# Adjacency-biased 128-head graph attention followed by hyperbolic graph convolution layers

A Trainium2 kernel in Tile, and a series of changes to it. Each change is traced through the code, then its result is given.

The first phase projects queries, keys and values into DRAM tiles, and a bound test picks one of two attention paths. The fast path walks 7 column chunks of at most 476, 32 groups of four heads and 13 pairs of key tiles; each pair is seeded into PSUM with adjacency minus a per-column bound, receives score matmuls, is exponentiated into `e0` to `e3` and is multiplied by the values into `po`. One half of `e0` in some pairs is computed on VectorE by `hand_exp`, a few instructions per pair. Meanwhile steps planned in `behind` transpose 128-row blocks of `adj` (class `Square`) for the next chunk, store them to `adjT` and write shifted copies to `adjS`. The printed loop fixes issue order, tracked dependences between tiles supply the waits, and later phases aggregate over `adjT`.

## The inputs

The reference program's inputs, by name, type and shape:

~~~text
x: float32 [3327, 128]
adj: float32 [3327, 3327]
L0_gnn_Wq: float32 [1024, 128]
L0_gnn_Wk: float32 [1024, 128]
L0_gnn_Wv: float32 [1024, 128]
L0_gnn_Wo: float32 [128, 1024]
L1_gnn_embed: float32 [128, 128]
L1_gnn_layer: float32 [256, 128]
L1_gnn_embed_bias: float32 [128]
L1_gnn_layer_bias: float32 [128]
L2_gnn_weight: float32 [128, 128]
L2_gnn_bias: float32 [128]
L3_gnn_W_in: float32 [128, 128]
L3_gnn_W_out: float32 [128, 128]
~~~

## The kernel

This version passes the check below. Parts that the changes do not touch are left out, as marked.

~~~python
from collections import deque
from contextlib import ExitStack
import concourse.bass as bass
import concourse.tile as tile
from concourse import mybir
from concourse._compat import with_exitstack
from concourse.bass import ds
from concourse.masks import make_identity
F32 = mybir.dt.float32
F32R = mybir.dt.float32r
I32 = mybir.dt.int32
AF = mybir.ActivationFunctionType
ALU = mybir.AluOpType
AX = mybir.AxisListType
PSUM = bass.MemoryType.PSUM
DRAM = bass.MemoryType.DRAM
P = 128
N = 3327
D = 128
H = 8
HD = D * H
NT = 26
NP = NT * P
NQ = NT // 2
KW = NP // 4
HEADS = D
GN = HEADS * N
GP = GN + 4 * P
NC = 7
CW = 476
AW = 19 * NT
NG = HEADS // 4
HALF_SCALE = 0.5 * D ** -0.5
BOUND_MAX = 10.0
NOTHING = -1.0e30
EXP_C = (753.2197875976562, 522.0919799804688, 180.93934631347656, 41.8090705871582, 7.287807941436768)
EXP_LAST = 0.0013276338577270508
EXP_BITS = 117 + 0.3594970703125
LOG2_E2 = 2.8853900817779268
EXP_LEAST = -110.0
ROUNDER = 12582912.0
LN_EPS = 1e-5
# ... lines 43 to 47 left out
def rows_of(t):
    return P - 1 if t == NT - 1 else P
def tiles_of(b):
    return range(4 * b, min(4 * b + 4, NT))
def pieces(m):
    return [(0, 112), (112, m)] if m == P - 1 else [(0, m)]
def width_of(c):
    return min(CW, N + 1 - c * CW)
def squares_of(c):
    return 0 if c < 0 else -(-min(CW * (c + 1), NP) // P)
@with_exitstack
def gnn_kernel(ctx: ExitStack, tc: tile.TileContext, x, adj, Wq, Wk, Wv, Wo, embed, layer,
               embed_bias, layer_bias, weight, bias, W_in, W_out, out):
    nc = tc.nc
    dram = ctx.enter_context(tc.tile_pool(name="dram", bufs=1, space=DRAM))
    const = ctx.enter_context(tc.tile_pool(name="const", bufs=1))
    ident = const.tile([P, P], F32, name="ident")
    make_identity(nc, ident)
    adjT = dram.tile([NP, NP], F32, name="adjT")
    by_tile = adjT.rearrange("(p t) n -> t p n", t=NT)
    adjS = dram.tile([NP, NP], F32, name="adjS")
    shifted_by_tile = adjS.rearrange("(p t) n -> t p n", t=NT)
    v_d = dram.tile([NP, HD], F32, name="v_d")
    n2_d = {s: dram.tile([GP], F32, name=f"n2{s}_d") for s in "qk"}
    kraw_d = dram.tile([H, GP], F32, name="kraw_d")
    qS_d = dram.tile([2, H, GP], F32, name="qS_d")
    kS_d = dram.tile([2, H, HEADS, NP], F32, name="kS_d")
    oT_d = dram.tile([H + 1, GP], F32, name="oT_d")
    rowmax_d = dram.tile([4, NP], F32, name="rowmax_d")
    bound_d = dram.tile([NP], F32, name="bound_d")
    shift_d = dram.tile([HEADS, NP], F32, name="shift_d")
    bmax = const.tile([P, NT], F32, name="bmax")
    def load_x(pool):
        xs = pool.tile([P, NT, D], F32, name="xs")
        nc.vector.memset(xs[96:P, NT - 1, :], 0.0)
        for p0, p1 in pieces(P - 1):
            nc.sync.dma_start(xs[p0:p1], x[p0 * NT:p1 * NT].rearrange("(p t) d -> p t d", t=NT))
        nc.sync.dma_start(xs[P - 1:P, 0:NT - 1, :],
                          x[(P - 1) * NT:N].rearrange("(p t) d -> p t d", p=1))
        return xs
    copies = [0]
    def evac(o, i, scale=None):
        copies[0] += 1
        if copies[0] % 2:
            if scale is None:
                nc.scalar.copy(o, i)
            else:
                nc.scalar.activation(o, i, AF.Copy, scale=scale)
        elif scale is None:
            nc.vector.tensor_copy(o, i)
        else:
            nc.vector.tensor_scalar(o, i, scale, None, op0=ALU.mult)
    def over_d(s):
        return s.unsqueeze(2).to_broadcast([P, NT, D])
    def over_t(v):
        return v.unsqueeze(1).to_broadcast([P, NT, D])
    class Small:
        def __init__(self, pool, pre):
            self.pool, self.pre, self.n = pool, pre, 0
        def new(self):
            self.n += 1
            return self.pool.tile([P, NT], F32, name=f"{self.pre}{self.n}")
        def tt(self, a, b, op):
            o = self.new()
            nc.vector.tensor_tensor(o, a, b, op=op)
            return o
        def mul(self, a, b):
            return self.tt(a, b, ALU.mult)
        def add(self, a, b):
            return self.tt(a, b, ALU.add)
        def ts(self, a, s1, op0, s2=None, op1=None):
            o = self.new()
            if op1 is None:
                nc.vector.tensor_scalar(o, a, s1, None, op0=op0)
            else:
                nc.vector.tensor_scalar(o, a, s1, s2, op0=op0, op1=op1)
            return o
        def recip(self, a):
            o = self.new()
            nc.vector.reciprocal(o, a)
            return o
        def div(self, a, b):
            return self.mul(a, self.recip(b))
        def act(self, a, f, scale=1.0):
            o = self.new()
            nc.scalar.activation(o, a, f, scale=scale)
            return o
        def fused(self, a, s, op0, b, op1):
            o = self.new()
            nc.vector.scalar_tensor_tensor(o, a, s, b, op0=op0, op1=op1)
            return o
        def sqrt(self, a):
            v = self.ts(a, 1e-30, ALU.max)
            s = self.act(v, AF.Sqrt, 0.25)
            return self.fused(self.div(v, s), 0.25, ALU.mult, s, ALU.add)
        def artanh(self, a, top):
            v = self.ts(a, top, ALU.min)
            v2 = self.mul(v, v)
            r = self.fused(v, 1.0, ALU.add, self.recip(self.ts(v, -1.0, ALU.mult, 1.0, ALU.add)), ALU.mult)
            g = self.act(r, AF.Ln)
            s = self.ts(v2, 1.0 / 13.0, ALU.mult)
            for k in (11.0, 9.0, 7.0, 5.0, 3.0):
                s = self.fused(s, 1.0 / k, ALU.add, v2, ALU.mult)
            s = self.fused(s, 1.0, ALU.add, v, ALU.mult)
            small = self.ts(v, 0.25, ALU.is_lt)
            d = self.fused(g, -0.5, ALU.mult, s, ALU.add)
            return self.fused(g, 0.5, ALU.mult, self.mul(small, d), ALU.add)
    def sumsq(sm, a, tmp):
        nc.scalar.activation(tmp, a, AF.Square)
        o = sm.new()
        nc.vector.tensor_reduce(o, tmp, axis=AX.X, op=ALU.add)
        return o
    def normed(sm, xs, h, tmp):
        s = sm.new()
        nc.vector.tensor_reduce(s, xs, axis=AX.X, op=ALU.add)
        mean = sm.ts(s, 1.0 / D, ALU.mult)
        nc.vector.tensor_tensor(h, xs, over_d(mean), op=ALU.subtract)
        var = sm.ts(sumsq(sm, h, tmp), 1.0 / D, ALU.mult, LN_EPS, ALU.add)
        r = sm.recip(sm.sqrt(var))
        nc.vector.tensor_tensor(h, h, over_d(r), op=ALU.mult)
        nc.vector.tensor_scalar(h, h, 0.0, None, op0=ALU.max)
    def transposed(psum, src, dst):
        for c in range(7):
            ps = psum.tile([P, 4, P], F32, name="ps_t")
            ts = tiles_of(c)
            for t in ts:
                nc.tensor.transpose(ps[:, t - 4 * c, :], src[:, t, :], ident)
            evac(dst[:, ts[0] * P:(ts[-1] + 1) * P],
                 ps[:, :len(ts), :].rearrange("p a b -> p (a b)"))
    def weight_T(pool, psum, w, name, order=None, scale=None):
        k = w.shape[0] // P
        raw = pool.tile([P, k, P], F32, name="w_raw", bufs=2)
        nc.sync.dma_start(raw, w.rearrange("(k p) d -> p k d", p=P))
        wt = pool.tile([P, k * P], F32, name=name)
        for k0 in range(0, k, 4):
            m = min(4, k - k0)
            ps = psum.tile([P, 4, P], F32, name="ps_t")
# ... lines 185 to 187 left out
            if order == "by element":
                i0, n = k0 * P // H, m * P // H
                evac(wt.rearrange("f (e i) -> f i e", e=H)[:, i0:i0 + n, :],
                     full.rearrange("f (i e) -> f i e", e=H), scale)
            else:
                evac(wt[:, k0 * P:(k0 + m) * P], full, scale)
        return wt
    def places(tensor, t0, nt, n_el, offset=0):
        return bass.AP(tensor=tensor.tensor, offset=tensor.offset + offset + t0 * P,
                       ap=[[NT * P, P], [GP, n_el], [1, nt * P]])
    class Square:
        def __init__(self, pool, s, small=None):
            self.pool, self.s = pool, s
            self.small = small or pool
            self.rm = self.small.tile([P, 4], F32, name=f"rm{s % 4}")
        def load(self, j):
            if j == 0:
                self.cols = self.pool.tile([P, NT, P], F32, name="cols")
            self.rows = self.pool.tile([P, KW], F32, name="rows")
            n0 = self.s * P + 32 * j
            m = min(32, N - n0)
            if m < 32:
                nc.gpsimd.memset(self.rows, 0.0)
            for i in range(4):
                w = KW - (i == 3)
                nc.sync.dma_start(self.rows[32 * i:32 * i + m, :w], adj[n0:n0 + m, i * KW:i * KW + w])
            nc.gpsimd.memset(self.rows[96:P, KW - 1:KW], NOTHING)
        def turn(self, j, half):
            t0 = half * NQ
            nc.vector.transpose(self.cols[:, t0:t0 + NQ, 32 * j:32 * j + 32],
                                self.rows.rearrange("p (x t) -> p t x", t=NT)[:, t0:t0 + NQ, :])
        def largest(self, j):
            nc.vector.tensor_reduce(self.rm[:, j:j + 1], self.rows, axis=AX.X, op=ALU.max)
        def store(self, to=by_tile):
            nc.sync.dma_start(to[:, :, self.s * P:(self.s + 1) * P].rearrange("t p n -> p t n"), self.cols)
        def spread(self):
            self.on_all = self.small.tile([P, P], F32, name="on_all")
            nc.sync.dma_start(self.on_all, bound_d[self.s * P:(self.s + 1) * P].unsqueeze(0).to_broadcast([P, P]))
        def shift(self, t0, t1):
            nc.gpsimd.tensor_tensor(self.cols[:, t0:t1, :], self.cols[:, t0:t1, :],
                                    self.on_all.unsqueeze(1).to_broadcast([P, t1 - t0, P]), op=ALU.subtract)
        def gather(self):
            for i in range(4):
                nc.sync.dma_start(rowmax_d[i, self.s * P:(self.s + 1) * P].rearrange("(j x) -> x j", x=32),
                                  self.rm[32 * i:32 * i + 32, :])
        def back(self):
            self.four = self.small.tile([P, 4], F32, name=f"four{self.s % 4}")
            nc.sync.dma_start(self.four, rowmax_d[:, self.s * P:(self.s + 1) * P].rearrange("i p -> p i"))
        def finish(self):
            b = self.small.tile([P, 1], F32, name=f"b{self.s % 4}")
            nc.vector.tensor_reduce(b, self.four, axis=AX.X, op=ALU.max)
            nc.vector.tensor_tensor(b, b, bmax[:, self.s:self.s + 1], op=ALU.add)
            nc.sync.dma_start(bound_d[self.s * P:(self.s + 1) * P].unsqueeze(1), b)
    def square(pool, s, small):
        q = Square(pool, s, small)
        for j in range(4):
            q.load(j)
            q.turn(j, 0)
            q.turn(j, 1)
            q.largest(j)
        q.store()
        return q
    def head_rows(tensor):
        return bass.AP(tensor=tensor.tensor, offset=tensor.offset, ap=[[N, HEADS], [1, N]])
    with tc.tile_pool(name="a1", bufs=1) as a1, tc.tile_pool(name="a2", bufs=2) as a2, \
            tc.tile_pool(name="a4", bufs=4) as a4, tc.tile_pool(name="a_t", bufs=1) as a_t, \
            tc.tile_pool(name="a_ps", bufs=6, space=PSUM) as a_ps, \
            tc.tile_pool(name="c_ps", bufs=1, space=PSUM) as c_ps:
        xs = load_x(a1)
        w_t = {"q": weight_T(a1, a_ps, Wq, "wq", "by element", HALF_SCALE),
               "k": weight_T(a1, a_ps, Wk, "wk", "by element"), "v": weight_T(a1, a_ps, Wv, "wv")}
        h = a1.tile([P, NT, D], F32, name="h")
        tmp = a1.tile([P, NT, D], F32, name="tmp")
        hT = a1.tile([P, NP], F32, name="hT")
        normed(Small(a1, "s"), xs, h, tmp)
        transposed(a_ps, h, hT)
        ends = a1.tile([H + 1, P], F32, name="ends")
# ... lines 265 to 267 left out
        def projected(s, t, b):
            ps = a_ps.tile([P, 4 * P], F32, name="ps_t")
            nc.tensor.matmul(ps, hT[:, t * P:(t + 1) * P], w_t[s][:, b * 512:(b + 1) * 512], start=True, stop=True)
            return ps
        bounds = []
        for t0 in range(0, NT, 2):
            for s in "kq":
                st = {i: a2.tile([P, H, 2 * P], F32R if s == "q" else F32, name=f"st_{s}{i}")
                      for i in range(2 if s == "q" else 1)}
                n2 = a2.tile([P, 2, P], F32, name=f"n2{s}")
                for i in range(2):
                    t = t0 + i
                    sq = a4.tile([P, H, P], F32, name="sq")
# ... lines 281 to 302 left out
        def bound_scores():
            kn = tmp.rearrange("p t d -> p (t d)")
            nc.sync.dma_start(kn[:, :N], head_rows(n2_d["k"]))
            km2 = a1.tile([P, 1], F32, name="km2")
# ... lines 307 to 311 left out
            b2 = a1.tile([P, NT], F32, name="b2")
            for b in range(7):
                ts = tiles_of(b)
                ps = a_ps.tile([P, 4, P], F32, name="ps_t")
# ... lines 316 to 322 left out
            fm = a1.tile([P, 1], F32, name="fm")
            nc.vector.tensor_reduce(fm, bmax, axis=AX.X, op=ALU.max)
            ps = c_ps.tile([P, P], F32, name="ps_k")
            nc.tensor.transpose(ps[:1, :], fm, ident)
            fm1 = a1.tile([1, 1], F32, name="fm1")
            nc.vector.tensor_reduce(fm1, ps[:1, :], axis=AX.X, op=ALU.max)
            wide = const.tile([1, 1], I32, name="wide")
            nc.vector.tensor_scalar(wide, fm1, BOUND_MAX, None, op0=ALU.is_gt)
            return wide
        def k_halves(e):
            raw = a2.tile([P, NP], F32, name="st_q0")
# ... lines 334 to 336 left out
            for r in range(2):
                hi = a2.tile([P, NQ, P], F32R, name="st_k0")
                lo = a2.tile([P, NQ, P], F32R, name="st_q1")
# ... lines 340 to 345 left out
        for t0 in range(0, NT, 2):
# ... lines 347 to 350 left out
            sv = a2.tile([P, 2, HD], F32, name="st_v")
# ... lines 352 to 356 left out
    with tc.tile_pool(name="d1", bufs=1) as d1, tc.tile_pool(name="d2", bufs=2) as d2, \
            tc.tile_pool(name="d_ps", bufs=2, space=PSUM) as d_ps:
        loose = nc.values_load(wide[0:1, 0:1], min_val=0, max_val=1)
        def whole(src, w, name):
            o = d2.tile([H, 2, w], F32, name=name)
            nc.sync.dma_start(o, src.rearrange("i e n -> e i n"))
            nc.vector.tensor_tensor(o[:, 0], o[:, 0], o[:, 1], op=ALU.add)
            return o[:, 0]
        def k_of(d):
            return whole(kS_d[:, :, ds(d, 1), :].rearrange("i e a n -> i e (a n)"), NP, "kh")
        def q_of(d, c0, w, name):
            return whole(qS_d[:, :, 0:GN].rearrange("i e (d n) -> i e d n", n=N)[
                :, :, ds(d, 1), c0:c0 + w].rearrange("i e a n -> i e (a n)"), w, name)
        with tc.If(loose > 0):
            for s in range(squares_of(0), NT):
                square(d2, s, d2)
            for t in range(NT):
                m = rows_of(t)
                ar = d1.tile([P, NP], F32, name="ar")
# ... lines 376 to 378 left out
                with tc.For_i(0, HEADS, 1) as d:
                    kh = k_of(d).rearrange("e (r q p) -> e r q p", r=2, q=NQ)
                    qh = q_of(d, t * P, m, "qh")
                    mx = d2.tile([P, 8], F32, name="mx")
                    for r in range(2):
                        for b in range(4):
                            nq = min(4, NQ - 4 * b)
                            ps = d_ps.tile([P, 4, P], F32, name="ps_x")
# ... lines 387 to 389 left out
                            sc = d2.tile([P, 4, P], F32, name="sc")
# ... lines 391 to 394 left out
                    m1 = d2.tile([P, 1], F32, name="m1")
# ... lines 396 to 398 left out
            for c in range(NC):
                c0 = c * CW
                w = min(CW, N - c0)
                ac = d1.tile([P, NT, CW], F32, name="ac")
                for t in range(NT):
                    nc.sync.dma_start(ac[:, t, :w], by_tile[t, :, c0:c0 + w])
                with tc.For_i(0, HEADS, 1) as d:
                    kh = k_of(d).rearrange("e (r q p) -> e r q p", r=2, q=NQ)
                    qh = q_of(d, c0, w, "qc")
                    mb = d2.tile([P, CW], F32, name="mb")
                    nc.sync.dma_start(mb[:, :w], shift_d[ds(d, 1), c0:c0 + w].to_broadcast([P, w]))
                    vh = d2.tile([P, NT, H], F32, name="vh")
                    nc.sync.dma_start(vh.rearrange("p t e -> p (t e)"), bass.AP(
                        tensor=v_d.tensor, offset=v_d.offset,
                        ap=[[N * H, HEADS], [NT * H, P], [1, NT * H]])[ds(d, 1)].rearrange("a p x -> (a p) x"))
                    va = d2.tile([P, NT, H + 1], F32, name="va")
                    nc.vector.memset(va, 1.0)
                    nc.vector.tensor_copy(va[:, :, 0:H], vh)
                    po = d_ps.tile([P, CW], F32, name="po_x")
                    for t in range(NT):
                        m = rows_of(t)
                        s = d_ps.tile([P, 4 * P], F32, name="ps_y")
                        nc.tensor.matmul(s[:m, :w], kh[:, t % 2, t // 2, :m], qh, start=True, stop=True)
                        ex = d2.tile([P, CW], F32, name="ex")
                        nc.vector.tensor_tensor(ex[:m, :w], s[:m, :w], ac[:m, t, :w], op=ALU.add)
                        nc.vector.tensor_tensor(ex[:m, :w], ex[:m, :w], mb[:m, :w], op=ALU.subtract)
                        nc.scalar.activation(ex[:m, :w], ex[:m, :w], AF.Exp, scale=2.0)
                        nc.tensor.matmul(po[:H + 1, :w], va[:m, t, :], ex[:m, :w],
                                         start=(t == 0), stop=(t == NT - 1))
                    oh = d2.tile([H + 1, CW], F32, name="oh")
                    nc.vector.tensor_copy(oh[:, :w], po[:H + 1, :w])
                    nc.sync.dma_start(oT_heads[:, ds(d, 1), c0:c0 + w].rearrange("e a n -> e (a n)"), oh[:, :w])
    with tc.tile_pool(name="e1", bufs=1) as e1, tc.tile_pool(name="e_adj", bufs=30) as e_adj, \
            tc.tile_pool(name="e2", bufs=2) as e2, tc.tile_pool(name="e_e", bufs=1) as e_e, \
            tc.tile_pool(name="e_t", bufs=1) as e_t, tc.tile_pool(name="e_h", bufs=1) as e_h, \
            tc.tile_pool(name="e_ps", bufs=1, space=PSUM) as e_ps:
        KT = [e1.tile([P, 3, NQ * P], F32R, name=f"KT{i}") for i in range(2)]
        QS = [e1.tile([P, 4, CW], F32R, name=f"QS{i}") for i in range(2)]
        VA = [e1.tile([P, NT, 4, H + 1], F32, name=f"VA{i}") for i in range(2)]
        seen = e1.tile([P, 3], F32, name="seen")
        S = e_ps.tile([P, 7, 512], F32, name="S")
        po = e_ps.tile([P, 512], F32, name="po")
        def load_qk(c, g):
            b = (c * NG + g) % 2
            w, c0 = width_of(c), c * CW
            for j in range(4):
                d = 4 * g + j
                k0, nk = max(0, j - 1), 1 if j in (0, 3) else 2
                q_d = qS_d[:, :, d * N + c0:d * N + c0 + w].rearrange("i e n -> (i e) n")
                for r in range(2):
                    r0 = 64 * r + 32 * (1 - j % 2)
                    k_d = kS_d[:, :, d, r * NQ * P:(r + 1) * NQ * P].rearrange("i e n -> (i e) n")
                    for i in range(2):
                        nc.sync.dma_start(KT[b][r0 + 16 * i:r0 + 16 * i + 16, k0:k0 + nk, :].bitcast(F32),
                                          k_d.unsqueeze(1).to_broadcast([16, nk, NQ * P]))
                    nc.sync.dma_start(QS[b][r0:r0 + 16, j, :w].bitcast(F32), q_d)
                    for i in range(2):
                        nc.sync.dma_start(QS[b][r0 + 16 + 8 * i:r0 + 24 + 8 * i, j, :w].bitcast(F32),
                                          q_d[8 - 8 * i:16 - 8 * i])
        def negate_q(c, g):
            b, w = (c * NG + g) % 2, width_of(c)
            for j in range(3):
                for r in range(2):
                    r0 = 64 * r + 32 * (1 - j % 2)
                    nc.gpsimd.tensor_scalar(QS[b][r0:r0 + 32, j + 1, :w], QS[b][r0:r0 + 32, j, :w].bitcast(F32),
                                            -1.0, 0.0, op0=ALU.mult, op1=ALU.add)
        def load_v(c, g):
            v = e2.tile([P, 4, NT * H], F32, name="VR", bufs=1)
            nc.sync.dma_start(v, bass.AP(tensor=v_d.tensor, offset=v_d.offset + 4 * g * N * H,
                                         ap=[[NT * H, P], [N * H, 4], [1, NT * H]]))
            return v
        def spread_v(c, g, v):
            nc.gpsimd.tensor_copy(VA[(c * NG + g) % 2][:, :, :, 0:H], v.rearrange("p j (t e) -> p t j e", e=H))
        def all_here(c, g):
            return nc.gpsimd.tensor_copy(seen, KT[(c * NG + g) % 2][:, :, 0].bitcast(F32))
        def unshifted(c):
            return max(0, min(width_of(c), squares_of(0) * P - c * CW))
        def load_adj(c, t, shift):
            a = e_adj.tile([P, CW], F32, name="a")
            w, m, c0 = width_of(c), unshifted(c), c * CW
            if m:
                nc.sync.dma_start(a[:, :m], by_tile[t, :, c0:c0 + m])
                nc.gpsimd.tensor_tensor(a[:, :m], a[:, :m], shift[:, :m], op=ALU.subtract)
            if m < w:
                nc.sync.dma_start(a[:, m:w], shifted_by_tile[t, :, c0 + m:c0 + w])
            return a
        def load_shift(c):
            m = unshifted(c)
            if m == 0:
                return None
            s = e2.tile([P, CW], F32, name="shb", bufs=1)
            nc.sync.dma_start(s[:, :m], bound_d[c * CW:c * CW + m].unsqueeze(0).to_broadcast([P, m]))
            return s
        with tc.If(loose < 1), tc.manual_schedule():
            for i in range(2):
                nc.gpsimd.memset(VA[i], 1.0)
            zero = e2.tile([P, CW], F32, name="OS", bufs=1)[:32]
            nc.vector.memset(zero, 0.0)
            for i in range(2):
                nc.vector.memset(QS[i][:, 0, :].bitcast(F32), 0.0)
            for bank in [S[:, i, :] for i in range(7)] + [po]:
                nc.tensor.matmul(bank[:, :CW], zero[:, :P], zero, start=True, stop=True)
            pairs = [(c, g, q) for c in range(NC) for g in range(NG) for q in range(NQ)]
            n = len(pairs)
            adj_of, shift_of, v_of, e_of, here = {}, {}, {}, {}, {}
            by_vector = deque()
            def banks(u):
                odd = (4 - 2 * u) % 7
                return (odd + 1) % 7, odd
# ... lines 508 to 510 left out
            def touch(u, rows, x):
                of = {banks(u)[r] for r in rows}
                for y, other in touched:
                    if not of & other and x.ins.engine != y.ins.engine:
                        tc.declare_no_dep(x.ins, y.ins, reason="other banks")
                for i in of:
                    if i in last:
                        tc.add_manual_dep(x.ins, last[i].ins.name, after, reason="the same bank")
                    last[i] = x
                touched.append((x, of))
            def bank(u, r):
                return S[:, banks(u)[r], :width_of(pairs[u][0])]
            def seed(u, r):
                c, g, q = pairs[u]
                w = width_of(c)
                touch(u, [r], nc.vector.tensor_copy(bank(u, r), adj_of[c][2 * q + r][:, :w]))
            def scores(u, j):
                c, g, q = pairs[u]
                w, b = width_of(c), (c * NG + g) % 2
                for r in range(2):
                    x = nc.tensor.matmul(
                        bank(u, r), KT[b][64 * r:64 * r + 64, max(0, j - 1), q * P:(q + 1) * P],
                        QS[b][64 * r:64 * r + 64, j, :w], start=False, stop=True, skip_group_check=True)
                    if (j, q, r) == (0, 0, 0):
                        tc.add_manual_dep(x.ins, here.pop(c * NG + g).ins.name, after, reason="the loads")
                    touch(u, [r], x)
            def exps(u, j):
                w, (even, odd) = width_of(pairs[u][0]), banks(u)
                e = e_of[u, j] = e_e.tile([P, 2, CW], F32, name=f"e{j}", bufs=(5, 4, 3, 2)[j])
                hand = j == 0 and by_hand(u)
                if even > odd and not hand:
                    touch(u, (0, 1), nc.scalar.activation(e[:, :, :w], S[:, odd:even + 1, :w], AF.Exp, scale=2.0))
                    return
                for r in range(1 if hand else 2):
                    touch(u, [r], nc.scalar.activation(e[:, 1 - r, :w], bank(u, r), AF.Exp, scale=2.0))
            def by_hand(u):
                return 0 <= u < n and pairs[u][2] in (0, 4, 8)
            def hand_exp(u):
                w = width_of(pairs[u][0])
                f, whole = (e_h.tile([P, CW], F32, name=f"h{i}")[:, :w] for i in range(2))
                power, e = whole.bitcast(I32), e_of[u, 0][:, 0, :w]
                touch(u, [1], nc.vector.tensor_scalar(f, bank(u, 1), LOG2_E2, EXP_LEAST, op0=ALU.mult, op1=ALU.max))
                yield
                nc.vector.tensor_scalar(whole, f, ROUNDER, ROUNDER, op0=ALU.add, op1=ALU.subtract)
                yield
                nc.vector.tensor_tensor(f, f, whole, op=ALU.subtract)
                yield
                nc.vector.tensor_scalar(power, whole, EXP_BITS, 2.0 ** 23, op0=ALU.add, op1=ALU.mult)
                for k in (4, 3, 2, 1):
                    yield
                    nc.vector.scalar_tensor_tensor(e, f if k == 4 else e, EXP_C[k], f, op0=ALU.add, op1=ALU.mult)
                yield
                nc.vector.scalar_tensor_tensor(e, e, EXP_C[0], power.bitcast(F32), op0=ALU.add, op1=ALU.mult)
            def heads_of(u, r):
                first = (u, r)
                if by_hand(u) and r == 1:
                    first = (u + 1, 0)
                elif by_hand(u - 1):
                    first = (u, 1) if r == 0 else (u - 1, 1)
                return [first] + [(u, r)] * 3
            def values(u, r):
                c, g, q = pairs[u]
                w, k = width_of(c), c * NG + g
                for j, (v, of) in enumerate(heads_of(u, r)):
                    nc.tensor.matmul(po[32 * j:32 * j + H + 1, :w], VA[k % 2][:, 2 * pairs[v][2] + of, j, :],
                                     e_of[v, j][:, 1 - of, :w], start=(q == 0 and r == 0),
                                     stop=(q == NQ - 1 and r == 1))
            def store(u):
                c, g, q = pairs[u]
                w = width_of(c)
                o = e2.tile([P, CW], F32, name="OS", bufs=1)
                nc.vector.tensor_copy(o[:, :w], po[:, :w])
                w = min(w, N - c * CW)
                for j in range(4):
                    d = 4 * g + j
                    nc.gpsimd.dma_start(oT_d[:, d * N + c * CW:d * N + c * CW + w], o[32 * j:32 * j + H + 1, :w])
            def loads(u):
                c, g, q = pairs[u]
                k = c * NG + g
                if k + 1 < NC * NG:
                    nxt = divmod(k + 1, NG)
                    if q == 1:
                        load_qk(*nxt)
                        v_of[k + 1] = load_v(*nxt)
                    if q == 4:
                        negate_q(*nxt)
                        spread_v(*nxt, v_of.pop(k + 1))
                        here[k + 1] = all_here(*nxt)
                if c + 1 < NC and (g, q) == (0, 0):
                    plan_squares(c)
                if g == NG - 1 and c + 1 < NC:
                    if q == 0:
                        shift_of[c + 1] = load_shift(c + 1)
                        adj_of[c + 1] = []
                    while len(adj_of[c + 1]) < min(NT, 2 * q + 6):
                        adj_of[c + 1].append(load_adj(c + 1, len(adj_of[c + 1]), shift_of[c + 1]))
            behind = {}
            def plan(u, f, *a):
                behind.setdefault(u, []).append((f, a))
            def plan_squares(c):
                for k, s in enumerate(range(squares_of(c), squares_of(c + 1))):
                    sq, u = Square(e_t, s), (c * NG + 7 * k + 1) * NQ
                    for j in range(4):
                        plan(u, sq.load, j)
                        plan(u + 7, sq.turn, j, 0)
                        plan(u + 11, sq.turn, j, 1)
                        plan(u + 12, sq.largest, j)
                        u += NQ
                    for k, f in ((0, sq.gather), (3, sq.back), (7, sq.finish), (8, sq.store), (10, sq.spread)):
                        plan(u + k, f)
                    for k in range(NQ):
                        plan(u + NQ + 5 + k, sq.shift, 2 * k, 2 * k + 2)
                    plan(u + 2 * NQ + 6, sq.store, shifted_by_tile)
            v0 = load_v(0, 0)
            load_qk(0, 0)
            shift_of[0] = load_shift(0)
            negate_q(0, 0)
            spread_v(0, 0, v0)
            here[0] = all_here(0, 0)
            adj_of[0] = [load_adj(0, t, shift_of[0]) for t in range(NT)]
            def in_slot(i):
                j = -i % 4
                return (i - 3 * j) // 4, j
            for i in range(-4, 4 * n + 15):
                u, j = in_slot(i)
                if 0 <= u < n:
                    exps(u, j)
                at = i % 4
                if i == -4:
                    seed(0, 0)
                if at == 0 and by_hand(i // 4):
                    by_vector.append(hand_exp(i // 4))
                if at == 0 and by_vector:
                    for k in range(2 if by_hand(i // 4) else 3):
                        if by_vector and next(by_vector[0], True):
                            by_vector.popleft()
                if at == 0 and i > 0:
                    for f, a in behind.pop(i // 4, ()):
                        f(*a)
                if at == 1 and (i + 3) // 4 < n:
                    seed((i + 3) // 4, 1)
                u = (i - 14) // 4
                if at == 2 and 0 <= u < n and pairs[u][2] == NQ - 1:
                    store(u)
                if at == 2 and (i + 6) // 4 < n:
                    seed((i + 6) // 4, 0)
                if at % 2:
                    for k in (1, 2):
                        u, j = in_slot(i + k)
                        if 0 <= u < n:
                            scores(u, j)
                    u, r = ((i - 11) // 4, 0) if at == 3 else ((i - 13) // 4, 1)
                    if 0 <= u < n:
                        values(u, r)
                if at == 0 and 0 <= i // 4 < n:
                    loads(i // 4)
    wts = ctx.enter_context(tc.tile_pool(name="wts", bufs=1))
    xs = load_x(wts)
    ones = wts.tile([P, 1], F32, name="ones")
    nc.vector.memset(ones, 1.0)
    def on_all(v, name):
        o = wts.tile([P, D], F32, name=name)
        nc.sync.dma_start(o, v.unsqueeze(0).to_broadcast([P, D]))
        return o
    def with_product(w, b):
        tmp = wts.tile([P, D], F32, name="w_tmp")
        nc.vector.tensor_tensor(tmp, w[:, 0:D], b, op=ALU.mult)
        nc.vector.tensor_reduce(w[:, D:D + 1], tmp, axis=AX.X, op=ALU.add)
        return w
    def row_sum(name, v):
        o, tmp = wts.tile([P, 1], F32, name=name), wts.tile([P, D], F32, name="w_tmp")
        nc.vector.tensor_tensor(tmp, v, v, op=ALU.mult)
        nc.vector.tensor_reduce(o, tmp, axis=AX.X, op=ALU.add)
        return o
    def clip_of(sm, n):
        return sm.ts(sm.recip(n), L2_MAXNORM, ALU.mult, 1.0, ALU.min)
    eb, lb, hb = on_all(embed_bias, "eb"), on_all(layer_bias, "lb"), on_all(bias, "hb")
    eb2, lb2, b2 = row_sum("eb2", eb), row_sum("lb2", lb), row_sum("b2", hb)
    with tc.tile_pool(name="w0", bufs=1) as w0:
        sm = Small(w0, "s")
        b2w = sm.new()
        nc.vector.tensor_copy(b2w, b2.to_broadcast([P, NT]))
        bn = sm.ts(sm.sqrt(b2w), L2_MIN_NORM, ALU.max)
        bt = sm.act(bn, AF.Tanh)
        bc = sm.mul(sm.div(bt, bn), clip_of(sm, sm.ts(bt, L2_MIN_NORM, ALU.max)))
        nc.vector.tensor_scalar(hb, hb, bc[:, 0:1], None, op0=ALU.mult)
    hb2 = row_sum("hb2", hb)
    emb_w = wts.tile([P, D + 1], F32, name="emb_w")
    nc.sync.dma_start(emb_w[:, 0:D], embed)
    lay_w = [wts.tile([P, D + 1], F32, name=f"lay_w{i}") for i in range(2)]
# ... lines 701 to 704 left out
    w_in = wts.tile([P, D], F32, name="w_in")
    nc.sync.dma_start(w_in, W_in)
    w_out = wts.tile([P, D], F32, name="w_out")
    nc.sync.dma_start(w_out, W_out)
    w2T = wts.tile([P, D + 1], F32, name="w2T")
    degT = wts.tile([P, NT], F32, name="degT")
    nc.vector.memset(degT, 1.0)
    with tc.tile_pool(name="f1", bufs=1) as f1, tc.tile_pool(name="f2", bufs=4) as f2, \
            tc.tile_pool(name="f_ps", bufs=3, space=PSUM) as f_ps:
        w_raw = f1.tile([P, D], F32, name="w_raw")
        nc.sync.dma_start(w_raw, weight)
        ps = f_ps.tile([P, 4, P], F32, name="ps_t")
# ... lines 717 to 719 left out
        wo = f1.tile([P, HD], F32, name="wo")
        nc.sync.dma_start(wo, Wo)
        wo_e = wo.rearrange("o (i e) -> o e i", e=H)
        woT = f1.tile([P, H, P], F32, name="woT")
        for k0 in (0, 4):
            ps = f_ps.tile([P, 4, P], F32, name="ps_t")
# ... lines 726 to 728 left out
        for t0 in range(0, NT, 2):
            ot = f2.tile([P, H + 1, 2 * P], F32, name="ot")
            (nc.sync if t0 % 4 else nc.gpsimd).dma_start(ot, places(oT_d, t0, 2, H + 1))
            rc = f2.tile([P, 2 * P], F32, name="rc")
# ... lines 733 to 735 left out
            for i in range(2):
                oT = f2.tile([P, H, P], F32, name="oT")
                for k0 in (0, 4):
                    ps = f_ps.tile([P, 4, P], F32, name="ps_t")
# ... lines 740 to 742 left out
                py = f_ps.tile([P, D], F32, name="ps_y")
# ... lines 744 to 746 left out
    big = ctx.enter_context(tc.tile_pool(name="big", bufs=1))
    strips = ctx.enter_context(tc.tile_pool(name="strips", bufs=4))
    part = ctx.enter_context(tc.tile_pool(name="part", bufs=3))
    banks_u = ctx.enter_context(tc.tile_pool(name="banks_u", bufs=1, space=PSUM))
    def bank_u(i):
        return banks_u.tile([P, 4 * P], F32, name=f"pu{i}")
    turn = [0]
    def next_bank():
        turn[0] += 1
        return bank_u(turn[0] % 7)
    def arr(name, w=D):
        return big.tile([P, NT, w], F32, name=name)
    def matT(name):
        return big.tile([P, NP], F32, name=name)
    def layer_norm(sm, xs, h):
        mv = sm.pool.tile([P, NT, 2], F32, name="mv")
        for t in range(NT):
            st = part.tile([P, 6], F32, name="st", bufs=8)
            nc.vector.bn_stats(st, xs[:, t, :])
            nc.vector.bn_aggr(mv[:, t, :], st)
        r = sm.recip(sm.sqrt(sm.ts(mv[:, :, 1], LN_EPS, ALU.add)))
        off = sm.mul(sm.ts(mv[:, :, 0], -1.0, ALU.mult), r)
        for t in range(NT):
            nc.scalar.activation(h[:, t, :], xs[:, t, :], AF.Relu, scale=r[:, t:t + 1], bias=off[:, t:t + 1])
    def columns_of(c):
        ts = tiles_of(c)
        return slice(ts[0] * P, (ts[-1] + 1) * P)
    def column_squares(sm, of, dst_of=None):
        o = sm.new()
        ps = bank_u(7)
        for c in range(7):
            ts = tiles_of(c)
            src = of(c)
            sq = part.tile([P, 4 * P], F32, name="sq")
# ... lines 781 to 788 left out
    def transposed_squares(sm, h, hT):
        def of(c):
            ps = next_bank()
            ts = tiles_of(c)
            for t in ts:
                nc.tensor.transpose(ps[:, (t - ts[0]) * P:(t - ts[0] + 1) * P], h[:, t, :], ident)
            return ps[:, :len(ts) * P]
        return column_squares(sm, of, lambda c: hT[:, columns_of(c)])
    def project(lhsT, w, take):
        k = w.shape[-1]
        step = 4 * P // k
        for t0 in range(0, NT, step):
            ts = range(t0, min(t0 + step, NT))
            ps = next_bank()
            for t in ts:
                nc.tensor.matmul(ps[:, (t - t0) * k:(t - t0 + 1) * k], lhsT[:, t * P:(t + 1) * P], w,
                                 start=True, stop=True)
            take(ts, ps[:, :len(ts) * k].rearrange("p (t o) -> p t o", o=k))
    def row_squares(dst, ts, rows):
        sq = part.tile([P, 4, P], F32, name="sq")
        nc.scalar.activation(sq[:, :len(ts), :], rows, AF.Square)
        nc.vector.tensor_reduce(dst[:, ts[0]:ts[-1] + 1], sq[:, :len(ts), :], axis=AX.X, op=ALU.add)
    def add_scaled(dst, a, s, b):
        nc.vector.scalar_tensor_tensor(dst, a, s, b, op0=ALU.mult, op1=ALU.add)
    def aggregate(y, strip_of, deg=None, also=None):
        width = [min(AW, N - c * AW) for c in range(7)]
        pu = [bank_u(c) for c in range(7)]
        for t in range(NT):
            m = rows_of(t)
            s = strips.tile([P, N], F32, name="strip")
# ... lines 819 to 828 left out
    def by_tiles(pu, width, uT):
        of_tile = uT.rearrange("f (t p) -> f t p", p=P)
        nc.vector.memset(uT[:, N:NP], 0.0)
        for c, w in enumerate(width):
            p0, k = c * AW // NT, w // NT
            evac(of_tile[:, :, p0:p0 + k], pu[c][:, :k * NT].rearrange("f (p t) -> f t p", t=NT))
        k *= NT
        evac(of_tile[:, 0:w - k, P - 1], pu[6][:, k:w])
    def strip_T(t, p0, p1):
        return by_tile[t, p0:p1, 0:N]
    def strip_rows(t, p0, p1):
        return adj[p0 * NT + t:min(p1 * NT, N):NT, :]
    def ball_sum(sm, coef, aa, ab, y2, least):
        xy = sm.mul(coef, ab)
        x2 = sm.mul(sm.mul(coef, coef), aa)
        e = sm.ts(xy, 2.0, ALU.mult, 1.0, ALU.add)
        rd = sm.recip(sm.ts(sm.fused(x2, y2[:, 0:1], ALU.mult, e, ALU.add), least, ALU.max))
        na = sm.fused(e, y2[:, 0:1], ALU.add, coef, ALU.mult)
        return sm.mul(na, rd), sm.mul(sm.ts(x2, -1.0, ALU.mult, 1.0, ALU.add), rd)
    def sum_norm(sm, al, be, aa, ab, y2):
        b2 = sm.fused(be, y2[:, 0:1], ALU.mult, be, ALU.mult)
        cross = sm.mul(sm.fused(al, 2.0, ALU.mult, be, ALU.mult), ab)
        return sm.sqrt(sm.add(sm.mul(sm.mul(al, aa), al), sm.add(b2, cross)))
    with tc.tile_pool(name="g1", bufs=1) as g1:
# ... lines 853 to 859 left out
        def take_a(ts, ps):
            nc.vector.tensor_copy(a[:, ts[0]:ts[-1] + 1, :], ps)
            row_squares(aa, ts, ps[:, :, 0:D])
# ... lines 863 to 887 left out
        def take_w(ts, ps):
            for t in ts:
                add_scaled(w1[:, t, :], ps[:, t - ts[0], :], cu[:, t:t + 1], w1[:, t, :])
            row_squares(ww, ts, w1[:, ts[0]:ts[-1] + 1, 0:D])
# ... lines 892 to 899 left out
    with tc.tile_pool(name="h1", bufs=1) as h1:
# ... lines 901 to 942 left out
    with tc.tile_pool(name="i1", bufs=1) as i1:
# ... lines 944 to 948 left out
        def over_degree(g):
            pos = sm.ts(g, 0.0, ALU.is_gt)
            return sm.recip(sm.add(sm.mul(g, pos), sm.ts(pos, -1.0, ALU.mult, 1.0, ALU.add)))
        def add_projected(c, ps, lhsT, w, r):
            ts = tiles_of(c)
            for t in ts:
                nc.tensor.matmul(ps[:, (t - ts[0]) * P:(t - ts[0] + 1) * P], lhsT[:, t * P:(t + 1) * P], w,
                                 start=True, stop=True)
            for t in ts:
                add_scaled(xs[:, t, :], ps[:, (t - ts[0]) * P:(t - ts[0] + 1) * P], r[:, t:t + 1], xs[:, t, :])
# ... lines 959 to 977 left out
_INS = ["x", "adj", "L0_gnn_Wq", "L0_gnn_Wk", "L0_gnn_Wv", "L0_gnn_Wo", "L1_gnn_embed", "L1_gnn_layer",
        "L1_gnn_embed_bias", "L1_gnn_layer_bias", "L2_gnn_weight", "L2_gnn_bias", "L3_gnn_W_in",
        "L3_gnn_W_out"]
_OUTS = [((N, D), "float32")]
def kernel(**inputs):
# ... lines 983 to 989 left out
    for name in _INS:
        a = _np.ascontiguousarray(inputs[name])
        arrays[f"in_{name}_dram"] = a
        args.append(nc.dram_tensor(f"in_{name}_dram", a.shape, _mybir.dt.from_np(a.dtype),
                                   kind="ExternalInput").ap())
    for i, (shape, dtype) in enumerate(_OUTS):
        dt = _mybir.dt.from_np(_np.dtype(dtype))
        args.append(nc.dram_tensor(f"out_{i}_dram", shape, dt, kind="ExternalOutput").ap())
# ... lines 998 to 1002 left out
~~~

## The check

Each version is built for the chip and then run in the instruction-level simulator with its race detector on. The run must end, and the outputs must be finite and agree with the reference within bounds. A version can fail by a data race (a PSUM bank conflict among them), a semaphore race, a deadlock, NaN or inf, wrong values, a read of memory that it has not written, or a refusal by the build. The simulator fills memory that was never written with NaN and refuses most reads of bytes that still belong to an earlier tile. Tile gives a tile its slot at its first write; tiles of one tag take their slots in the order in which the code first writes them, while other ready work may be reordered; a deadlock over slots is found when the kernel is built.

## Change 1, to the kernel above

~~~diff
--- before.py
+++ after.py
@@ -616,11 +616,11 @@
                         plan(u + 11, sq.turn, j, 1)
                         plan(u + 12, sq.largest, j)
                         u += NQ
-                    for k, f in ((0, sq.gather), (3, sq.back), (7, sq.finish), (8, sq.store), (10, sq.spread)):
+                    for k, f in ((0, sq.store), (0, sq.gather), (3, sq.back), (7, sq.finish), (10, sq.spread)):
                         plan(u + k, f)
                     for k in range(NQ):
-                        plan(u + NQ + 5 + k, sq.shift, 2 * k, 2 * k + 2)
-                    plan(u + 2 * NQ + 6, sq.store, shifted_by_tile)
+                        plan(u + NQ + k, sq.shift, 2 * k, 2 * k + 2)
+                    plan(u + 2 * NQ + 1, sq.store, shifted_by_tile)
             v0 = load_v(0, 0)
             load_qk(0, 0)
             shift_of[0] = load_shift(0)
~~~

The change stores each square's `cols` to `adjT` eight pairs earlier, ahead of `gather`, and moves the `shift` steps and the `adjS` store five pairs earlier. Two things are to be checked: whether the `adjT` store reads `cols` after the last `turn` and before the first in-place `shift`, and whether `on_all` holds the square's finished bounds before the first `shift` subtracts it.

After the `j` loop `u` has advanced by 4 * 13, so the last piece (j = 3) was planned from u - 13: its `plan(u + 11, sq.turn, j, 1)` falls at u - 2. `behind.pop(i // 4, ())` runs pairs in ascending order. `sq.store` now stands at u and the first `sq.shift` at u + 13. Both touch `cols`, a tracked tile, so the store waits for the last `turn`, and the in-place subtraction waits for the store. `adjT` receives complete, unshifted columns, which `strip_T` needs.

`finish` at u + 7 writes 128 entries of `bound_d`; `spread` at u + 10 reads those 128 into `on_all`; `shift` reads `on_all` from u + 13 to u + 25. The Trainium skill's DMA page says that a shared queue does not order two dependent DMAs and a completion wait does; `bound_d` is a tracked tile, so that wait exists. The `adjS` store at u + 27 follows the last shift, and the next square first writes the single `cols` slot at u + 46 or later.

Verdict: it passes the check.

Result: the version passed the check.

## Change 2, to the kernel above

~~~diff
--- before.py
+++ after.py
@@ -638,17 +638,10 @@
                 at = i % 4
                 if i == -4:
                     seed(0, 0)
-                if at == 0 and by_hand(i // 4):
-                    by_vector.append(hand_exp(i // 4))
-                if at == 0 and by_vector:
-                    for k in range(2 if by_hand(i // 4) else 3):
-                        if by_vector and next(by_vector[0], True):
-                            by_vector.popleft()
-                if at == 0 and i > 0:
-                    for f, a in behind.pop(i // 4, ()):
-                        f(*a)
-                if at == 1 and (i + 3) // 4 < n:
-                    seed((i + 3) // 4, 1)
+                if at == 1:
+                    for u, r in (((i + 3) // 4, 1), ((i + 7) // 4, 0)):
+                        if u < n:
+                            seed(u, r)
                 u = (i - 14) // 4
                 if at == 2 and 0 <= u < n and pairs[u][2] == NQ - 1:
                     store(u)
~~~

The change replaces the loop's `hand_exp`, `by_vector` and `behind` steps and its `seed` call with a loop issuing two seeds when `at == 1`. Two things are to be checked: whether the half of `e0` that `exps` leaves out for `by_hand` pairs is written before `values` reads it, and whether the `adjT` and `adjS` columns that `load_adj` reads for later chunks are written.

For a pair with q in (0, 4, 8), `exps(u, 0)` runs `for r in range(1 if hand else 2)` and so writes only `e[:, 1, :w]`. The other half, `e_of[u, 0][:, 0, :w]`, is written by `hand_exp` alone, and the diff removes the only call of it. Pair 0 has q = 0. `heads_of(1, 1)` takes `by_hand(u - 1)` and returns `(0, 1)` first, so `values(1, 1)`, issued at i = 17, reads `e_of[0, 0][:, 0, :w]`.

No instruction has written that half. The `e_e` pool lies in space that closed first-phase pools used, so the bytes still belong to earlier tiles and the read is refused. On a chip, leftover bytes would enter `po`.

The second place is broken too. `plan_squares` still fills `behind`, but nothing pops it, so squares 4 onward are never loaded or stored and `adjS` stays empty. `load_adj(1, ...)` first reads there at pair 31 * 13 = 403, i = 1612, long after i = 17, so the `e0` read is met first.

Verdict: it reads memory that it has not written, or goes out of bounds.

Result: the version read memory that it had not written, or went out of bounds.

~~~text
RuntimeError: Attempt to read data for sbuf tensor e0_6008 (id: 973) accessed memory that's potentially conflicting with
  - st_q1_1162 (line 275, id: 166)
  - st_q1_1552 (line 339, id: 232)
  - st_q1_1558 (line 339, id: 234)
~~~

## Change 3, on top of change 1

~~~diff
--- before.py
+++ after.py
@@ -612,15 +612,14 @@
                     sq, u = Square(e_t, s), (c * NG + 7 * k + 1) * NQ
                     for j in range(4):
                         plan(u, sq.load, j)
-                        plan(u + 7, sq.turn, j, 0)
-                        plan(u + 11, sq.turn, j, 1)
-                        plan(u + 12, sq.largest, j)
+                        plan(u + 6, sq.turn, j, 0)
+                        plan(u + 7, sq.turn, j, 1)
+                        plan(u + 8, sq.largest, j)
                         u += NQ
-                    for k, f in ((0, sq.store), (0, sq.gather), (3, sq.back), (7, sq.finish), (10, sq.spread)):
-                        plan(u + k, f)
-                    for k in range(NQ):
-                        plan(u + NQ + k, sq.shift, 2 * k, 2 * k + 2)
-                    plan(u + 2 * NQ + 1, sq.store, shifted_by_tile)
+                    plan(u - 4, sq.store)
+                    plan(u - 4, sq.gather)
+                    plan(u + 2, sq.back)
+                    plan(u + NQ, sq.finish)
             v0 = load_v(0, 0)
             load_qk(0, 0)
             shift_of[0] = load_shift(0)
~~~

The change plans `turn`, `largest`, `store` and `gather` earlier, moves `back` and `finish`, and no longer plans `spread`, `shift` or the `adjS` store. Two things are to be checked: whether every `adjS` column that `load_adj` reads through `shifted_by_tile` has been written, and whether `store` and `gather` at `u - 4` follow the last `turn` and `largest` of their square.

In the version it starts from, `plan(u + 2 * NQ + 1, sq.store, shifted_by_tile)` is the only printed writer of `adjS`. `square` calls `q.store()` with its default `to=by_tile`, and the remaining `plan(u - 4, sq.store)` uses that default as well. `load_adj` keeps `shifted_by_tile[t, :, c0 + m:c0 + w]`. In chunk 0, `unshifted(0)` is min(476, 512) = 476 = `w`, so that branch is skipped. In chunk 1, m = 512 - 476 = 36, so 440 columns, 512 to 951, come from `adjS`.

`loads` issues `load_adj(1, 0, ...)` at g = 31, q = 0, which is pair 403. `adjS` has received no byte by then, so the DMA reads only the simulator's NaN fill there; a chip would seed scores with leftover memory.

The second place holds. With j = 3 planned from u - 13, the last `turn` is at u - 6 and the last `largest` at u - 5, both ahead of `store` and `gather` at u - 4. That keeps `adjT` and `rowmax_d` right but does nothing for `adjS`.

Verdict: it produces NaN or inf.

Result: the version produced NaN or inf.

~~~text
NonfiniteError: adjS_66 has 56320 nan elements, 100%
~~~

## Change 4, on top of change 1

~~~diff
--- before.py
+++ after.py
@@ -65,8 +65,6 @@
     make_identity(nc, ident)
     adjT = dram.tile([NP, NP], F32, name="adjT")
     by_tile = adjT.rearrange("(p t) n -> t p n", t=NT)
-    adjS = dram.tile([NP, NP], F32, name="adjS")
-    shifted_by_tile = adjS.rearrange("(p t) n -> t p n", t=NT)
     v_d = dram.tile([NP, HD], F32, name="v_d")
     n2_d = {s: dram.tile([GP], F32, name=f"n2{s}_d") for s in "qk"}
     kraw_d = dram.tile([H, GP], F32, name="kraw_d")
@@ -218,14 +216,8 @@
                                 self.rows.rearrange("p (x t) -> p t x", t=NT)[:, t0:t0 + NQ, :])
         def largest(self, j):
             nc.vector.tensor_reduce(self.rm[:, j:j + 1], self.rows, axis=AX.X, op=ALU.max)
-        def store(self, to=by_tile):
-            nc.sync.dma_start(to[:, :, self.s * P:(self.s + 1) * P].rearrange("t p n -> p t n"), self.cols)
-        def spread(self):
-            self.on_all = self.small.tile([P, P], F32, name="on_all")
-            nc.sync.dma_start(self.on_all, bound_d[self.s * P:(self.s + 1) * P].unsqueeze(0).to_broadcast([P, P]))
-        def shift(self, t0, t1):
-            nc.gpsimd.tensor_tensor(self.cols[:, t0:t1, :], self.cols[:, t0:t1, :],
-                                    self.on_all.unsqueeze(1).to_broadcast([P, t1 - t0, P]), op=ALU.subtract)
+        def store(self):
+            nc.sync.dma_start(by_tile[:, :, self.s * P:(self.s + 1) * P].rearrange("t p n -> p t n"), self.cols)
         def gather(self):
             for i in range(4):
                 nc.sync.dma_start(rowmax_d[i, self.s * P:(self.s + 1) * P].rearrange("(j x) -> x j", x=32),
@@ -428,7 +420,7 @@
                     oh = d2.tile([H + 1, CW], F32, name="oh")
                     nc.vector.tensor_copy(oh[:, :w], po[:H + 1, :w])
                     nc.sync.dma_start(oT_heads[:, ds(d, 1), c0:c0 + w].rearrange("e a n -> e (a n)"), oh[:, :w])
-    with tc.tile_pool(name="e1", bufs=1) as e1, tc.tile_pool(name="e_adj", bufs=30) as e_adj, \
+    with tc.tile_pool(name="e1", bufs=1) as e1, tc.tile_pool(name="e_adj", bufs=28) as e_adj, \
             tc.tile_pool(name="e2", bufs=2) as e2, tc.tile_pool(name="e_e", bufs=1) as e_e, \
             tc.tile_pool(name="e_t", bufs=1) as e_t, tc.tile_pool(name="e_h", bufs=1) as e_h, \
             tc.tile_pool(name="e_ps", bufs=1, space=PSUM) as e_ps:
@@ -471,23 +463,16 @@
             nc.gpsimd.tensor_copy(VA[(c * NG + g) % 2][:, :, :, 0:H], v.rearrange("p j (t e) -> p t j e", e=H))
         def all_here(c, g):
             return nc.gpsimd.tensor_copy(seen, KT[(c * NG + g) % 2][:, :, 0].bitcast(F32))
-        def unshifted(c):
-            return max(0, min(width_of(c), squares_of(0) * P - c * CW))
         def load_adj(c, t, shift):
             a = e_adj.tile([P, CW], F32, name="a")
-            w, m, c0 = width_of(c), unshifted(c), c * CW
-            if m:
-                nc.sync.dma_start(a[:, :m], by_tile[t, :, c0:c0 + m])
-                nc.gpsimd.tensor_tensor(a[:, :m], a[:, :m], shift[:, :m], op=ALU.subtract)
-            if m < w:
-                nc.sync.dma_start(a[:, m:w], shifted_by_tile[t, :, c0 + m:c0 + w])
+            w = width_of(c)
+            nc.sync.dma_start(a[:, :w], by_tile[t, :, c * CW:c * CW + w])
+            nc.gpsimd.tensor_tensor(a[:, :w], a[:, :w], shift[:, :w], op=ALU.subtract)
             return a
         def load_shift(c):
-            m = unshifted(c)
-            if m == 0:
-                return None
             s = e2.tile([P, CW], F32, name="shb", bufs=1)
-            nc.sync.dma_start(s[:, :m], bound_d[c * CW:c * CW + m].unsqueeze(0).to_broadcast([P, m]))
+            nc.sync.dma_start(s[:, :width_of(c)], bound_d[c * CW:c * CW + width_of(c)].unsqueeze(0)
+                              .to_broadcast([P, width_of(c)]))
             return s
         with tc.If(loose < 1), tc.manual_schedule():
             for i in range(2):
@@ -602,7 +587,7 @@
                     if q == 0:
                         shift_of[c + 1] = load_shift(c + 1)
                         adj_of[c + 1] = []
-                    while len(adj_of[c + 1]) < min(NT, 2 * q + 6):
+                    while len(adj_of[c + 1]) < min(NT, 2 * q + 4):
                         adj_of[c + 1].append(load_adj(c + 1, len(adj_of[c + 1]), shift_of[c + 1]))
             behind = {}
             def plan(u, f, *a):
@@ -612,15 +597,14 @@
                     sq, u = Square(e_t, s), (c * NG + 7 * k + 1) * NQ
                     for j in range(4):
                         plan(u, sq.load, j)
-                        plan(u + 7, sq.turn, j, 0)
-                        plan(u + 11, sq.turn, j, 1)
-                        plan(u + 12, sq.largest, j)
+                        plan(u + 6, sq.turn, j, 0)
+                        plan(u + 7, sq.turn, j, 1)
+                        plan(u + 8, sq.largest, j)
                         u += NQ
-                    for k, f in ((0, sq.store), (0, sq.gather), (3, sq.back), (7, sq.finish), (10, sq.spread)):
-                        plan(u + k, f)
-                    for k in range(NQ):
-                        plan(u + NQ + k, sq.shift, 2 * k, 2 * k + 2)
-                    plan(u + 2 * NQ + 1, sq.store, shifted_by_tile)
+                    plan(u - 4, sq.store)
+                    plan(u - 4, sq.gather)
+                    plan(u + 2, sq.back)
+                    plan(u + NQ, sq.finish)
             v0 = load_v(0, 0)
             load_qk(0, 0)
             shift_of[0] = load_shift(0)
@@ -664,8 +648,8 @@
                         values(u, r)
                 if at == 0 and 0 <= i // 4 < n:
                     loads(i // 4)
+    xs = load_x(const)
     wts = ctx.enter_context(tc.tile_pool(name="wts", bufs=1))
-    xs = load_x(wts)
     ones = wts.tile([P, 1], F32, name="ones")
     nc.vector.memset(ones, 1.0)
     def on_all(v, name):
~~~

The change removes `adjS`, subtracts bounds in `load_adj`, cuts `e_adj` to 28 buffers, retimes the square steps and loads `xs` into `const`. Two things are to be checked: whether each `load_adj` paced by `2 * q + 4` takes an `e_adj` slot whose last `seed` is issued earlier, and whether `adjT` and `bound_d` are complete for a chunk's columns before `load_adj` and `load_shift` read them.

At g = 31 and pair q, the next chunk reaches 2q + 4 tiles, 26 at most. With 26 tiles per chunk and 28 slots, 26 + 2q + 4 - 28 = 2q + 2 current tiles must be done, namely 0 to 2q + 1. `seed(u, 0)` is issued at i = 4u - 6 and `seed(u, 1)` at 4u - 3, both before `loads(u)` at 4u, and group 31 is the chunk's last. Every slot wait rests on a seed already issued.

The last `turn` is at u - 6, `largest` at u - 5, `store` and `gather` at u - 4, `back` at u + 2, `finish` at u + 13. A chunk's fourth square has u = 338 pairs in, so `finish` is at 351, while `load_shift` and `load_adj` start at 403. Squares cover the columns: 8 * 128 = 1024 against 952, and 26 * 128 = 3328 for the last chunk.

`xs` adds 13,312 bytes to `const`. The phase's printed tiles, padded, come to 211,776 bytes, inside the 208 KiB on the Trainium skill's SBUF page.

Verdict: it passes the check.

Result: the version passed the check.

## Change 5, to the kernel above

~~~diff
--- before.py
+++ after.py
@@ -471,23 +471,16 @@
             nc.gpsimd.tensor_copy(VA[(c * NG + g) % 2][:, :, :, 0:H], v.rearrange("p j (t e) -> p t j e", e=H))
         def all_here(c, g):
             return nc.gpsimd.tensor_copy(seen, KT[(c * NG + g) % 2][:, :, 0].bitcast(F32))
-        def unshifted(c):
-            return max(0, min(width_of(c), squares_of(0) * P - c * CW))
         def load_adj(c, t, shift):
             a = e_adj.tile([P, CW], F32, name="a")
-            w, m, c0 = width_of(c), unshifted(c), c * CW
-            if m:
-                nc.sync.dma_start(a[:, :m], by_tile[t, :, c0:c0 + m])
-                nc.gpsimd.tensor_tensor(a[:, :m], a[:, :m], shift[:, :m], op=ALU.subtract)
-            if m < w:
-                nc.sync.dma_start(a[:, m:w], shifted_by_tile[t, :, c0 + m:c0 + w])
+            w = width_of(c)
+            nc.sync.dma_start(a[:, :w], by_tile[t, :, c * CW:c * CW + w])
+            nc.gpsimd.tensor_tensor(a[:, :w], a[:, :w], shift[:, :w], op=ALU.subtract)
             return a
         def load_shift(c):
-            m = unshifted(c)
-            if m == 0:
-                return None
             s = e2.tile([P, CW], F32, name="shb", bufs=1)
-            nc.sync.dma_start(s[:, :m], bound_d[c * CW:c * CW + m].unsqueeze(0).to_broadcast([P, m]))
+            nc.sync.dma_start(s[:, :width_of(c)], bound_d[c * CW:c * CW + width_of(c)].unsqueeze(0)
+                              .to_broadcast([P, width_of(c)]))
             return s
         with tc.If(loose < 1), tc.manual_schedule():
             for i in range(2):
~~~

The change makes `load_adj` read every column from `adjT` and subtract `shb` on GpSimd, while squares still write `adjS`. Two things are to be checked: whether the `adjT` store takes `cols` before `shift` alters it, so that each bound is subtracted once, and whether `finish` has written `bound_d` for all of a chunk's columns before `load_shift` reads them.

The last `turn` of a square is planned at u - 2, `sq.store` at u + 8 and the first `sq.shift` at u + 18. All three use the tracked tile `cols`, so the store waits for the turns, and the in-place subtraction waits for the store. `adjT` therefore holds raw columns. `load_adj` now takes all `w` columns from `by_tile` and subtracts `shift[:, :w]` in `a`. `adjS` is still written, but the diff removes the line of `load_adj` that read it, so each bound reaches a seed once.

A chunk's fourth square has u = 26 * 13 = 338 pairs into the chunk, which puts `finish` at 345. `load_shift(c + 1)` is issued at 31 * 13 = 403 and waits on the tracked `bound_d`. The squares finished by then reach column 1024 for chunk 1, which ends at 952, and 3328 for chunk 6, which ends at 2856 + 472 = 3328. The single `shb` slot is free, since the previous chunk's 26 subtractions were issued before that chunk began.

Verdict: it passes the check.

Result: the version passed the check.

## Change 6, on top of change 5

~~~diff
--- before.py
+++ after.py
@@ -609,11 +609,11 @@
                         plan(u + 11, sq.turn, j, 1)
                         plan(u + 12, sq.largest, j)
                         u += NQ
-                    for k, f in ((0, sq.gather), (3, sq.back), (7, sq.finish), (8, sq.store), (10, sq.spread)):
+                    for k, f in ((0, sq.store), (0, sq.gather), (3, sq.back), (7, sq.finish), (10, sq.spread)):
                         plan(u + k, f)
                     for k in range(NQ):
-                        plan(u + NQ + 5 + k, sq.shift, 2 * k, 2 * k + 2)
-                    plan(u + 2 * NQ + 6, sq.store, shifted_by_tile)
+                        plan(u + NQ + k, sq.shift, 2 * k, 2 * k + 2)
+                    plan(u + 2 * NQ + 1, sq.store, shifted_by_tile)
             v0 = load_v(0, 0)
             load_qk(0, 0)
             shift_of[0] = load_shift(0)
~~~

The change plans the `adjT` store before `gather` and runs the `shift` steps and the `adjS` store five pairs earlier. Two things are to be checked: whether the `adjT` store reads `cols` complete after the last `turn` and still unshifted, since `load_adj` subtracts the bound itself, and whether the `adjS` store finishes reading `cols` before the next square's `turn` writes that slot.

The j = 3 piece starts at u - 13, so `plan(u + 11, sq.turn, j, 1)` lands at u - 2. The `adjT` store is now at u, and `shift` k is at u + 13 + k, first at u + 13. `store` reads `cols` after the turns wrote all four 32-column blocks, and the first shift, writing the same tracked tile, waits for that DMA to finish. `adjT` holds complete raw columns, and the subtraction of `shb` in `load_adj` is the only one that reaches a seed.

The thirteenth shift, k = 12, falls at u + 25 and the `adjS` store at u + 27. Squares of one chunk start 7 * 13 = 91 pairs apart, so the next one loads at u + 39 and its first `turn` is at u + 46. `cols` has one buffer in `e_t`, and a tile takes its slot at its first write, here that `turn`. The release it waits for depends on every accessor of the old tile, the `adjS` DMA included, and that DMA was issued 19 pairs earlier.

Verdict: it passes the check.

Result: the version passed the check.

## Change 7, on top of change 4

~~~diff
--- before.py
+++ after.py
@@ -556,10 +556,14 @@
             def values(u, r):
                 c, g, q = pairs[u]
                 w, k = width_of(c), c * NG + g
-                for j, (v, of) in enumerate(heads_of(u, r)):
-                    nc.tensor.matmul(po[32 * j:32 * j + H + 1, :w], VA[k % 2][:, 2 * pairs[v][2] + of, j, :],
-                                     e_of[v, j][:, 1 - of, :w], start=(q == 0 and r == 0),
+                for j in range(4):
+                    nc.tensor.matmul(po[32 * j:32 * j + H + 1, :w], VA[k % 2][:, 2 * q + r, j, :],
+                                     e_of[u, j][:, 1 - r, :w], start=(q == 0 and r == 0),
                                      stop=(q == NQ - 1 and r == 1))
+                if r == 0:
+                    return
+                for j in range(4):
+                    del e_of[u, j]
             def store(u):
                 c, g, q = pairs[u]
                 w = width_of(c)
@@ -597,14 +601,14 @@
                     sq, u = Square(e_t, s), (c * NG + 7 * k + 1) * NQ
                     for j in range(4):
                         plan(u, sq.load, j)
-                        plan(u + 6, sq.turn, j, 0)
-                        plan(u + 7, sq.turn, j, 1)
-                        plan(u + 8, sq.largest, j)
+                        plan(u + 7, sq.turn, j, 0)
+                        plan(u + 11, sq.turn, j, 1)
+                        plan(u + 12, sq.largest, j)
                         u += NQ
-                    plan(u - 4, sq.store)
-                    plan(u - 4, sq.gather)
-                    plan(u + 2, sq.back)
-                    plan(u + NQ, sq.finish)
+                    plan(u - 1, sq.store)
+                    plan(u - 1, sq.gather)
+                    plan(u + 5, sq.back)
+                    plan(u + 12, sq.finish)
             v0 = load_v(0, 0)
             load_qk(0, 0)
             shift_of[0] = load_shift(0)
~~~

The change makes `values` use each pair's own `e_of` tiles in order, deletes them afterwards, and retimes the square steps. Two things are to be checked: whether the last `hand_exp` write to `e_of[u, 0]` is issued before `values(u, 1)` reads that half and its entry is deleted, and whether `store` and `gather` at `u - 1` follow the last `turn` and `largest`.

`hand_exp(u)` needs nine `next` calls, the ninth making the last write of `e`. It gets 2 at i = 4u, where `by_hand` holds, 3 at 4u + 4, 3 at 4u + 8 and the ninth at 4u + 12. Hand pairs are at least four apart, so the next generator starts at 4u + 16 at the earliest and none queues behind another. `values(u, 1)` is issued at i = 4u + 13 and reads `e_of[u, 0][:, 0, :w]`, a tracked dependence on a write already issued. The generator took its view at i = 4u, so `del e_of[u, j]` after the last reader removes nothing still needed. `e0` has five slots, and its next owner is written at 4u + 20.

For j = 3 the turns fall at u - 6 and u - 2, and `largest` at u - 13 + 12 = u - 1. `store` and `gather` share u - 1, but the list runs in the order planned, and `largest` was appended first inside the loop. `finish` at u + 12 is 350 pairs into the chunk, before `load_shift` at 403.

Verdict: it passes the check.

Result: the version passed the check.
